# A change to a kernel

A Trainium2 kernel in raw Bass. Each change is traced through the code before it is run; then its result is given, and at the end why.

## The kernel

This version passes the check below. Parts that the changes do not touch are left out, as marked.

~~~python
import math
from collections import deque
from contextlib import ExitStack
import concourse.bass as bass
from concourse import mybir
class Item:
    def __init__(self, at, per, c, total):
        self.at, self.per, self.c, self.total = at, per, c, total
        self.index = c if at is None else at * per + c
    def of(self, ring, passes=0):
        slot = self.c % ring
        n = self.c // ring + passes * len(range(slot, self.total, ring))
# ... lines 13 to 17 left out
def run_steps(eng, per_turn, stages):
    def events(turn):
        found = []
        for order, (lag, stage, items, total, lo, hi) in enumerate(stages):
# ... lines 22 to 26 left out
    def run(turn, at):
        for _, order, i, _ in events(turn):
            lag, stage, items, total, lo, hi = stages[order]
# ... lines 30 to 33 left out
    first = min((s[0] + s[4]) // s[2] for s in stages)
    end = max(-(-(s[0] + s[5]) // s[2]) for s in stages)
    kinds = [([(p, o) for p, o, _, _ in events(t)], any(e[3] for e in events(t))) for t in range(first, end)]
    t = first
    while t < end:
# ... lines 39 to 41 left out
        if stretch >= 3 and t > 0:
            with eng.Fori(t, t + stretch) as at:
                run(t, at)
        else:
            for s in range(t, t + stretch):
                run(s, None)
        t += stretch
class Plan:
# ... lines 50 to 56 stand in the diff
            return n_nodes * (min(max(rank, 0.0), n_edges) / n_edges) ** 2
        def most(count):
# ... lines 59 to 105 stand in the diff
                n = min(4, self.tiles_of[i] - t)
                q = len(self.quads)
                self.quads.append((i, self.slot_of[i] + t, t, n))
                for u in range(n):
                    lo, hi = self.bands[self.slot_of[i] + t + u]
                    for b in range(lo // block, -(-hi // block)):
                        p0, p1 = (max(lo, b * block) - b * block) // slabs, (min(hi, (b + 1) * block) - b * block) // slabs
                        use.append((place[b], q, u, b, p0, p1 - p0))
        self.last_pair, self.first_use, self.last_use = [0] * len(self.quads), [blocks] * len(self.quads), [0] * len(self.quads)
        for m, (pos, q, u, b, p0, pw) in enumerate(sorted(use)):
            self.pairs.append((q, u, b, p0, pw))
            self.pairs_at[pos].append(m)
            self.last_pair[q] = m
# ... lines 119 to 134 stand in the diff
                self.runs[-1][2] += 1
            else:
                self.runs.append([i, b, 1])
        self.hots, self.hot_of, open_at = [], [], {}
        for m, (q, u, b, p0, pw) in enumerate(self.pairs):
            h = open_at.get((q, u))
            if h is not None and self.hots[h][3] + pw <= part:
                self.hot_of.append((h, self.hots[h][3]))
# ... lines 143 to 148 left out
class Count:
    def __init__(self):
        self.n = 0
    def up(self, by=1):
        self.n += by
        return self.n
def gnn_kernel(nc, x, src, dst, edge_attr, w0, b0, g0, be0, w1, b1, g1, be1, mw1, mb1, mw2, mb2, out):
    fp32, fp16, bf16, i32 = mybir.dt.float32, mybir.dt.float16, mybir.dt.bfloat16, mybir.dt.int32
# ... lines 157 to 160 left out
    ds = bass.ds
    N, D = x.shape
    E = src.shape[0]
    P, S = 128, 8
    BLOCK = P * S
# ... lines 166 to 168 left out
    U = 4
    GROUP = P * U
# ... lines 171 to 173 left out
    WIDE = D + 1
    SPARE = PADDED
    COLS = BLOCKS * S
    HALF = COLS // 2
    EPS = 1e-5
    HS = S // 2 * D
    HB = BLOCK // 2
# ... lines 181 to 184 left out
    BATCHES = -(-BLOCKS // 4)
    X_RING, Y_RING, HOTS, QUADS, ATTRS, ROWS_P = 10, 10, 6, 12, 5, 4
    HIGHS = 5
    CHUNK = 24
# ... lines 189 to 195 stand in the diff
    CHUNKS = [(t, min(CHUNK, TILES - t), S * max(hi - lo for lo, hi in plan.spans[t:t + CHUNK]))
              for t in range(0, TILES, CHUNK)]
    HOT_COLS = max(c for _, _, c in CHUNKS)
# ... lines 199 to 204 stand in the diff
    accum_d, accum_w = (nc.dram_tensor(n, (PADDED + GROUP, w), fp32, kind="Internal").ap()
                        for n, w in (("accum_d", D), ("accum_w", WIDE)))
# ... lines 207 to 212 stand in the diff
    def wide(t, w):
        return t[:, 0:S * w].rearrange("p (s d) -> p s d", s=S)
    def row(v):
        return v.rearrange("(a d) -> a d", a=1)
# ... lines 217 to 220 left out
    def groups(lag, stage):
        return (lag, stage, 4, GROUPS, 0, GROUPS)
    def behind(r, lead):
# ... lines 224 to 226 left out
        def blocks(d, stage, lo=0, hi=BLOCKS):
# ... lines 228 to 239 left out
    with ctx:
        held.append(ctx)
        def sb(name, shape, dt=fp32):
            return held[-1].enter_context(nc.sbuf_tensor(name, shape, dt))
        def sbs(name, n, shape, dt=fp32):
            return [sb(f"{name}{i}_", shape, dt) for i in range(n)]
        def sem(name):
            return held[-1].enter_context(nc.semaphore(name))
        def sems(name, n):
            return [sem(f"{name}{i}") for i in range(n)]
        in_band = sb("in_band", [1, 1], i32)
        ps = [ctx.enter_context(nc.psum_tensor(f"ps{i}", [P, 2, 512], fp32)) for i in range(4)]
# ... lines 252 to 257 stand in the diff
        applied, cols_done, scales_done, spread_done = (
# ... lines 259 to 265 stand in the diff
            held.append(fast)
            ident_f = sb("ident_f", [P, P])
# ... lines 268 to 285 left out
            with early:
                held.append(early)
                ones = sb("ones", [P, P])
                edge_rows, edge_rowsf = sb("edge_rows", [P, 4, P], i32), sb("edge_rowsf", [P, 4, P])
                base_node = sb("base_node", [P, TILES])
                e_part, e_high, e_low, e_rel = (
                    sb(n, [P, TILES], i32) for n in ("e_part", "e_high", "e_low", "e_rel"))
# ... lines 293 to 296 left out
                zeros_b = sb("zeros_b", [P, HALF], fp16)
# ... lines 298 to 304 stand in the diff
                above, within = sb("above", [P, SLOTS]), sb("within", [P, SLOTS])
                fits, deg_sum = sb("fits", [P, 1]), sb("deg_sum", [P, 1])
# ... lines 307 to 311 left out
            z_f = sbs("z_f", 2, [P, BLOCK])
            attr_f = sbs("attr_f", ATTRS, [P, 4 * D])
# ... lines 314 to 317 left out
            quad_in, attr_in, out_stored = sems("quad_in", QUADS), sems("attr_in", ATTRS), sems("out_stored", Y_RING)
            self_done, summed_f, skip_done, messages, out_done, quad_split, high_done = (
                sem(n) for n in ("self_done", "summed_f", "skip_done", "messages", "out_done",
                                 "quad_split", "high_done"))
            kept = sems("kept", X_RING)
            x_shifted, gained_f = sem("x_shifted"), sem("gained_f")
            pair_done, hot_ready_f, evicted, projected, tanh_done, normed_f = (
                sem(n) for n in ("pair_done", "hot_ready_f", "evicted", "projected", "tanh_done", "normed_f"))
# ... lines 326 to 329 left out
        with general:
# ... lines 331 to 358 left out
            place = sb("place", [P, GROUP])
            before = sb("before", [P, U, GROUP], bf16)
# ... lines 361 to 389 left out
            mean2_b, mdiff_b, m2sum_b, mdiff2_b, var_b, rstd_b, ln_b_b = (
# ... lines 391 to 404 stand in the diff
            part_taken = sems("part_taken", 2)
            hot_used = sems("hot_used", 2)
# ... lines 407 to 415 stand in the diff
            d_ab = sem("d_ab")
# ... lines 417 to 430 left out
        def all_done(eng, ring_sems, total, passes, value):
            for j, s in enumerate(ring_sems):
                eng.wait_ge(s, value * passes * len(range(j, total, len(ring_sems))))
        def block_cols(i):
            return slice(i * S, (i + 1) * S)
        def slabs(t, w):
# ... lines 437 to 446 left out
        def stored_before(stage, n):
            blocks = sum(min(4, BLOCKS - 4 * m) for m in range(n % 3, BATCHES, 3))
# ... lines 449 to 464 left out
        def quad_landed(layer, q):
            slot, n = quad_slot(layer, q)
# ... lines 467 to 470 left out
        def high_free(eng, turn):
            if turn >= HIGHS:
                b_layer, b_q = divmod(turn - HIGHS, QUAD_N)
                eng.wait_ge(pair_done, b_layer * PAIRS + plan.last_pair[b_q] + 1)
        def hot_view(slot, pw):
            return hot[slot][:, 0:S * pw].rearrange("e (s p) -> e s p", p=pw)
        def prologue_sync(sp):
            sp.dma_start(edge_rows[:, 0:3, :], dst[0:WHOLE * P].rearrange("(g p e) -> p g e", p=P, e=P)).then_inc(lin_in, 16)
            sp.wait_ge(dve_part, TAIL_CLEARED)
            sp.dma_start(edge_rows[0:FULL - WHOLE, 3, :], dst[WHOLE * P:FULL * P].rearrange("(p e) -> p e", e=P)
                         ).then_inc(lin_in, 16)
            sp.dma_start(edge_rows[FULL - WHOLE:FULL - WHOLE + 1, 3, 0:E - FULL * P], row(dst[FULL * P:E])
                         ).then_inc(lin_in, 16)
            for tile, w, b in ((w0a_f, w0, b0), (mw2a_f, mw2, mb2)):
                sp.dma_start(tile[0:D, :], w).then_inc(fast_weights, 16)
                sp.dma_start(tile[D:D + 1, :], row(b)).then_inc(fast_weights, 16)
            sp.dma_start(w1s_f[:, :], w1).then_inc(fast_weights, 16)
            sp.dma_start(w1a_f[D + 2:D + 3, :], row(b1)).then_inc(fast_weights, 16)
            sp.dma_start(mw1s_f[:, :], mw1).then_inc(fast_weights, 16)
            for tile, v in ((mb1s_f, mb1), (g0c_f, g0)):
                sp.dma_start(tile[:, :], v.rearrange("(d a) -> d a", a=1)).then_inc(fast_weights, 16)
# ... lines 492 to 509 stand in the diff
                                 ).then_inc(stored[k // 4 % 3], 16)
# ... lines 511 to 514 left out
        def fast_sync(sp):
            for layer in range(2):
                table_written(sp, layer)
                w = (D + 1, D + 3)[layer]
                table, to, to_w = ((table0, table1, D + 3), (table1, table2, D + 2))[layer]
# ... lines 520 to 543 left out
                for i in range(-3, BLOCKS + lag):
# ... lines 545 to 552 left out
                    if k >= 0:
                        if layer == 0:
                            sp.wait_ge(applied, BLOCKS + k + 1)
                        sp.wait_ge(cols_done, (layer + 1) * BATCHES + k // 4 + 1)
# ... lines 557 to 562 stand in the diff
                    k = i + 3
                    if k >= 4:
# ... lines 565 to 567 left out
                    sp.dma_start(in_f[k % 4][:, 0:S * (D + 2)], rows(table2, plan.at[k])).then_inc(in_ready[k % 4], 16)
                for q in plan.quads_at[i + 2] if 0 <= i + 2 < BLOCKS else ():
# ... lines 570 to 580 stand in the diff
                    parts = parts_at(k)
                    sp.dma_start(rows(out, plan.at[k], parts),
                                 y_f[k % Y_RING][0:parts, :, :].rearrange("p s d -> p (s d)")
                                 ).then_inc(out_stored[k % Y_RING], 16)
# ... lines 585 to 590 stand in the diff
            pool.affine_select(out=ident_f[:, :], in_=ident_f[:, :], compare_op=ALU.not_equal, fill=1.0,
                               base=0, pattern=[[-1, P]], channel_multiplier=1).then_inc(pool_set, 1)
            t = 0
            while t < TILES:
                lo, first = plan.spans[t][0], t
                while t < TILES and plan.spans[t][0] == lo:
                    t += 1
                last = pool.memset(base_node[:, first:t], float(lo * BLOCK))
            last.then_inc(pool_set, 1)
            pool.memset(zeros_b[:, :], 0.0)
            pool.iota(count_p[:, :, :], [[1, P], [0, CHUNK]], base=0, channel_multiplier=0,
# ... lines 602 to 610 stand in the diff
            pool.memset(band_lo[:, :], 0.0)
            pool.memset(band_hi[:, :], 0.0).then_inc(pool_set, 1)
            pool.wait_ge(pool_set, SET_EMPTY)
            bands = sorted(plan.bands.items())
            first = len(bands) // 2
            def set_bands(some):
                for slot, (lo, hi) in some:
                    pool.memset(band_lo[:, slot:slot + 1], float(lo))
                    last = pool.memset(band_hi[:, slot:slot + 1], float(hi))
                if some[-1] == bands[-1]:
                    last.then_inc(pool_set, 1)
# ... lines 622 to 642 left out
        def spread(eng, i):
# ... lines 644 to 650 left out
        def vector_parts(dve):
            step = Count()
# ... lines 653 to 704 left out
            def small0(n, at):
# ... lines 706 to 711 left out
                at = step.up()
# ... lines 713 to 716 left out
                mean_read[id(stat_a[j])] = scales_done, n + 1
                yield True
# ... lines 719 to 725 stand in the diff
                dve.tensor_copy(edge_rowsf[:, :, :], edge_rows[:, :, :]).then_inc(dve_part, 1)
                dve.wait_ge(pool_set, SET_BASES)
                dve.wait_ge(pe_part, TURNED_EDGES)
                dve.tensor_tensor(e_rel[:, :], ps[1][:, 0, 0:TILES], base_node[:, :], ALU.subtract).then_inc(v_step, 1)
                dve.wait_ge(v_step, step.up())
# ... lines 731 to 733 left out
                dve.wait_ge(v_step, step.up())
                dve.tensor_copy(part_h[:, :], e_part[:, :])
                dve.tensor_tensor(col_h[:, :], e_high[:, :], e_low[:, :], ALU.add).then_inc(v_step, 1)
                dve.wait_ge(v_step, step.up())
                dve.wait_ge(pool_set, SET_COUNTS)
# ... lines 739 to 747 left out
                for i, b, n in plan.runs:
                    h, c = divmod(b * S, HALF)
                    last = dve.tensor_scalar(deg_f[:, i * S:(i + n) * S], ps[0][:, h, c:c + n * S], 1.0, None, ALU.add)
                    if i + n in (16, BLOCKS):
                        last.then_inc(dve_part, 1)
            def roots(first, end, known):
# ... lines 754 to 756 left out
                dve.wait_ge(v_step, step.up())
                dve.tensor_tensor(sq_f[:, cols], recip_f[:, cols], recip_f[:, cols], ALU.mult).then_inc(v_step, 1)
                dve.wait_ge(v_step, step.up())
                dve.scalar_tensor_tensor(out=root_f[:, cols], in0=sq_f[:, cols], scalar=-0.5, in1=deg_f[:, cols],
                                         op0=ALU.mult, op1=ALU.mult).then_inc(v_step, 1)
                dve.wait_ge(v_step, step.up())
                dve.scalar_tensor_tensor(out=ds2[:, cols, 0], in0=root_f[:, cols], scalar=1.5, in1=recip_f[:, cols],
                                         op0=ALU.add, op1=ALU.mult).then_inc(v_step, 1)
                dve.wait_ge(v_step, step.up())
                dve.tensor_tensor(ds2[:, cols, 1], ds2[:, cols, 0], deg_f[:, cols], ALU.mult).then_inc(v_step, 1)
                dve.wait_ge(v_step, step.up())
# ... lines 768 to 777 stand in the diff
                dve.tensor_scalar(turn_w1[:, 0:1], g0c_f[:, :], -1.0, None, ALU.mult).then_inc(dve_part, 1)
            def take_w1():
# ... lines 780 to 788 stand in the diff
                dve.tensor_copy(dst_of[:, :], ps[1][:, 0, 0:SLOTS]).then_inc(v_step, 1)
                dve.wait_ge(pe_part, TURNED_SRC)
                dve.tensor_copy(src_of[:, :], ps[1][:, 1, 0:SLOTS])
                dve.wait_ge(v_step, step.up())
                dve.wait_ge(pool_set, SET_BANDS)
                dve.tensor_tensor(above[:, :], dst_of[:, :], band_lo[:, :], ALU.is_ge)
                dve.tensor_tensor(within[:, :], dst_of[:, :], band_hi[:, :], ALU.is_lt).then_inc(v_step, 1)
                dve.wait_ge(v_step, step.up())
                dve.scalar_tensor_tensor(out=above[:, :], in0=above[:, :], scalar=1.0, in1=within[:, :], op0=ALU.mult,
# ... lines 798 to 807 stand in the diff
                    dve.wait_ge(x0_in[n % len(x0_in)], 16 * (n // len(x0_in) * 4 + len(range(4 * n, min(4 * n + 4, BLOCKS)))))
# ... lines 809 to 811 left out
                    if at:
                        waiting.append(small0(n, at))
# ... lines 814 to 816 left out
            def layers():
                def split_quad(layer, q):
                    n, w = plan.quads[q][3], (D + 1, D + 3, D + 2)[layer]
                    g, _ = quad_slot(layer, q)
# ... lines 821 to 837 left out
                def one_hots(layer, i):
                    for m in plan.pairs_at[i]:
                        h, begun = plan.hot_of[m]
                        if begun:
                            continue
                        q, u, first, pw = plan.hots[h]
                        slot, turn = hot_slot(layer, h)
# ... lines 845 to 928 left out
                def take_messages(i):
                    for q in plan.quads_at[i]:
                        n = plan.quads[q][3]
                        g, _ = quad_slot(2, q)
# ... lines 933 to 963 left out
                        skip(i)
# ... lines 965 to 976 stand in the diff
            act.activation(root_f[:, FIRST_COLS:COLS], deg_f[:, FIRST_COLS:COLS], ACT.Sqrt).then_inc(root_known, 1)
            act.activation(deg_copy[:, :], deg_f[:, :], ACT.Identity, accum_out=deg_sum[:, :]).then_inc(deg_summed, 1)
# ... lines 979 to 981 left out
            for i in range(BLOCKS):
                k, n = i % len(x0_f), i // 4
                to = row_slabs(i, D + 1)
# ... lines 985 to 992 left out
                act.activation(to[:, 0:ROWS_P, 0:D], x0_f[k][:, 0:ROWS_P, :], ACT.Relu).then_inc(applied, 1)
        def fast_scalar(act):
# ... lines 995 to 997 left out
            def evict(layer, i):
                w = (D + 1, D + 3, D)[layer]
                done = layer * BLOCKS + i
# ... lines 1001 to 1019 left out
            def scale_rows(i):
                n = i // 4
                to, y = row_slabs(i, D + 3), y_f[i % Y_RING]
# ... lines 1023 to 1079 left out
            def hide(i):
                for h in range(2):
# ... lines 1082 to 1084 left out
                    act.activation(hid_f[i % 2][0:D, h * HB:(h + 1) * HB], ps[2][0:D, h, :], ACT.Relu,
                                   bias=mb1s_f[:, :]).then_inc(hidden_done, 1)
# ... lines 1087 to 1097 left out
        def prologue_tensor(pe):
# ... lines 1099 to 1108 left out
            for m, (t0, n, c) in enumerate(CHUNKS):
# ... lines 1110 to 1112 left out
                for t in range(n):
                    b, e = plan.spans[t0 + t]
                    for h in range(2):
                        lo, hi = max(b * S, h * HALF), min(e * S, (h + 1) * HALF)
# ... lines 1117 to 1124 left out
            pe.wait_ge(counted, SUPERS)
            pe.matmul(ps[2][:, 0, 0:SUPERS], ones[:, :], counts[:, :], start=True, stop=True).then_inc(pe_part, 1)
            pe.wait_ge(dve_part, W1_READY)
            pe.matmul(ps[3][0:2, 0, 0:D], turn_w1[:, :], w1s_f[:, :], start=True, stop=True).then_inc(pe_part, 1)
            pe.wait_ge(dve_part, DST_READY)
            turn(dst_rowsf, 0)
            pe.wait_ge(dve_part, SRC_READY)
            turn(src_rowsf, 1)
# ... lines 1133 to 1138 stand in the diff
                acc = ps[(layer * BLOCKS + i) % 2]
                w = (D + 1, D + 3, D)[layer]
                if layer < 2:
                    earlier = layer * len(range(i % 4, BLOCKS, 4))
                    pe.wait_ge(in_ready[i % 4], 16 * (earlier + i // 4 + 1))
                    own = slabs(in_f[i % 4], w)
# ... lines 1145 to 1154 left out
            def gather_edges(layer, i):
                acc = ps[(layer * BLOCKS + i) % 2]
                w, wide_w = (D, D + 2, D)[layer], (D + 1, D + 3, D + 2)[layer]
                for m in plan.pairs_at[i]:
                    q, u, _, p0, pw = plan.pairs[m]
                    h_n, at = plan.hot_of[m]
                    slot, turn = hot_slot(layer, h_n)
# ... lines 1162 to 1172 left out
            def project(layer, i):
                w = (D + 1, D + 3)[layer]
                to = ps[2 + i % 2]
# ... lines 1176 to 1452 left out
        def general_vector(dve):
# ... lines 1454 to 1502 left out
            def variance(st, m2, md, ms, md2, va, step, src_t, var_ready, passes=0):
                def stage(it):
                    j, _ = it.of(4, passes)
                    s, done = step, 3 * (it.index + passes * BLOCKS)
# ... lines 1507 to 1519 left out
                    dve.scalar_tensor_tensor(out=va[j][:, :], in0=ms[j][:, :], scalar=1.0 / D, in1=md2[j][:, :],
                                             op0=ALU.mult, op1=ALU.add).then_inc(var_ready[j], 1)
# ... lines 1522 to 1536 left out
            def apply0(it):
                j, n = it.of(4)
                dve.wait_ge(c_ab[j], 2 * n + 2)
                for i in range(ROWS_V):
# ... lines 1541 to 1547 stand in the diff
            def one_round(r, lead):
                blocks, halves, at_step = behind(r, lead)
# ... lines 1550 to 1574 left out
                def take_rows(it):
# ... lines 1576 to 1876 left out
        block = ctx.enter_context(nc.Block())
# ... lines 1878 to 1908 left out
def kernel(**inputs):
# ... lines 1910 to 1914 left out
    for name in _INS:
        a = np.ascontiguousarray(inputs[name])
        arrays[f"in_{name}"] = a
        args.append(nc.dram_tensor(f"in_{name}", a.shape, mybir.dt.from_np(a.dtype), kind="ExternalInput").ap())
    x = inputs["x"]
    args.append(nc.dram_tensor("out_0", x.shape, mybir.dt.float32, kind="ExternalOutput").ap())
    gnn_kernel(nc, *args)
    return run_bass_kernel_spmd(nc, [arrays], core_ids=[0]).results[0]["out_0"]
~~~

## The check

Each version is built for the chip and then run in the instruction-level simulator with its race detector on. The run must end, and the outputs must be finite and agree with the reference within bounds. A version can fail by a data race, a semaphore race, a deadlock, NaN or inf, wrong values, a read of memory that it has not written, or a refusal by the build. The simulator fills memory that was never written with NaN and refuses most reads of bytes that still belong to an earlier tile.

## Change 1, to the kernel above

~~~diff
--- before.py
+++ after.py
@@ -50,7 +50,7 @@
     def __init__(self, n_nodes, n_edges, part, slabs):
         block = part * slabs
         blocks = -(-n_nodes // block)
-        z, spread = 4.5, 1500
+        z, heads, run, per, gap, far = 4.5, 7, 24, 4, 470.0, 1400.0
         def before(n):
             return n_edges * math.sqrt(min(n, n_nodes) / n_nodes)
         def node_of(rank):
@@ -59,47 +59,85 @@
             return ((z + math.sqrt(z * z + 4 * max(count + 2, 0))) / 2) ** 2
         def least(count):
             return ((-z + math.sqrt(z * z + 4 * max(count - 2, 0))) / 2) ** 2
-        supers, b = [], 0
-        while b < blocks:
-            e = b + 1
-            while e < blocks and before((e + 1) * block) - before(b * block) <= spread:
+        def share(rank, sign):
+            zz = 25.0
+            r = min(max(rank, 0), n_edges)
+            root = math.sqrt(max(zz * r * (1 - r / n_edges), 0.0) + zz * zz / 4)
+            return min(max((r + zz / 2 + sign * root) / (n_edges + zz), 0.0), 1.0)
+        self.spans = []
+        for first in range(0, n_edges, part):
+            lo = int(n_nodes * share(first - 2, -1) ** 2) // block
+            hi = min(n_nodes - 1, math.ceil(n_nodes * share(min(first + part, n_edges) + 2, 1) ** 2)) // block
+            self.spans.append((lo, hi + 1))
+        chains = [(b, b + 1) for b in range(heads)]
+        while chains[-1][1] < blocks:
+            b = e = chains[-1][1]
+            while e < blocks and (e == b or before(e * block) - before(b * block) < run * part):
                 e += 1
-            supers.append((b, e))
-            b = e
-        self.supers, self.tiles_of, self.slot_of, self.bands = supers, [], [], {}
+            chains.append((b, blocks if blocks - e < 4 else e))
+        self.pins, self.tiles_of, self.slot_of, self.bands, self.behind, self.chain_of = [], [], [], {}, [], []
+        self.supers_of = []
         slot = 0
-        for i, (b, e) in enumerate(supers):
+        for c, (b, e) in enumerate(chains):
             first, stop = b * block, min(e * block, n_nodes)
-            c = before(stop) - before(first)
-            t_n = math.ceil((c + z * math.sqrt(c) + 2) / part)
-            if slot // part != (slot + t_n - 1) // part:
-                slot = -(-slot // part) * part
-            self.tiles_of.append(t_n)
-            self.slot_of.append(slot)
-            for t in range(t_n):
-                if i + 1 < len(supers):
-                    lo = node_of(before(first) + least(part * t))
-                    hi = node_of(before(first) + most(part * t + part - 1)) + 1
-                else:
-                    behind = part * (t_n - t) - 1
-                    lo = node_of(n_edges - most(behind))
-                    hi = node_of(n_edges - least(behind - part + 1)) + 1
-                lo = max(first, int(lo) // (2 * slabs) * 2 * slabs)
-                hi = min(stop, -(-math.ceil(hi) // (2 * slabs)) * 2 * slabs)
-                self.bands[slot + t] = (lo, hi)
-            slot += t_n
+            r0, count = before(first), before(stop) - before(first)
+            step, tiles = (far, 3 * per) if e == b + 1 else (gap, per)
+            pins = [first]
+            while True:
+                n = round(node_of(r0 + len(pins) * step) / (2 * slabs)) * 2 * slabs
+                if before(n) - r0 > count - 0.55 * step:
+                    break
+                pins.append(n)
+            at = [before(n) - r0 for n in pins]
+            begin = [j * tiles for j in range(len(pins))]
+            end = max(begin[j] + math.ceil((count - at[j] + z * math.sqrt(count - at[j]) + 2) / part)
+                      for j in range(len(pins)))
+            begin.append(max(end, begin[-1] + 1))
+            pins.append(stop)
+            self.supers_of.append(list(range(len(self.pins), len(self.pins) + len(pins) - 1)))
+            for j in range(len(pins) - 1):
+                t_n = begin[j + 1] - begin[j]
+                if slot // part != (slot + t_n - 1) // part:
+                    slot = -(-slot // part) * part
+                self.pins.append(pins[j])
+                self.tiles_of.append(t_n)
+                self.slot_of.append(slot)
+                self.behind.append(begin[j] * part)
+                self.chain_of.append(c)
+                for t in range(begin[j], begin[j + 1]):
+                    lo = min(node_of(r0 + at[k] + least(part * (t - begin[k]))) for k in range(j + 1))
+                    hi = min(node_of(r0 + at[k] + most(part * (t - begin[k]) + part - 1)) + 1 for k in range(j + 1))
+                    hi = min(pins[j + 1], -(-math.ceil(hi) // (2 * slabs)) * 2 * slabs)
+                    lo = min(max(first, int(lo) // (2 * slabs) * 2 * slabs), hi - 2 * slabs)
+                    self.bands[slot + t - begin[j]] = (lo, hi)
+                slot += t_n
         self.slots = -(-slot // part) * part
-        self.order, self.at, left, tiles, done = [], [], list(range(len(supers))), 0, 0
+        self.near_end = []
+        for n, t_n in zip(self.pins, self.tiles_of):
+            left = n_edges - before(n)
+            self.near_end.append(left - z * math.sqrt(left) - 2 < part * t_n)
+        wide = part * part
+        self.looked, self.below = [], []
+        for n in self.pins:
+            groups = [(min(lo for lo, _ in some) * block, max(hi for _, hi in some) * block)
+                      for some in (self.spans[t:t + part] for t in range(0, len(self.spans), part))]
+            under = [g for g, (_, hi) in enumerate(groups) if hi <= n]
+            open_ = [g for g, (lo, hi) in enumerate(groups) if lo < n < hi]
+            g0, g1 = (min(open_), max(open_) + 1) if open_ else (len(under) - 1 if under else 0, len(under) if under else 1)
+            self.looked.append((g0, g1))
+            pads = len(groups) * wide - n_edges if g1 == len(groups) else 0
+            self.below.append(g0 * wide + (g1 - g0) * wide / 2 - pads)
+        self.order, self.at, left, tiles, done = [], [], list(range(len(chains))), 0, 0
         total = sum(self.tiles_of)
+        chain_tiles = [sum(self.tiles_of[i] for i in some) for some in self.supers_of]
         while left:
-            i = min(left, key=lambda i: (abs(tiles + self.tiles_of[i] - total * (
-                done + supers[i][1] - supers[i][0]) / blocks), i))
-            left.remove(i)
-            self.order.append(i)
-            tiles, done = tiles + self.tiles_of[i], done + supers[i][1] - supers[i][0]
-            self.at += range(*supers[i])
+            c = min(left, key=lambda c: (abs(tiles + chain_tiles[c] - total * (
+                done + chains[c][1] - chains[c][0]) / blocks), c))
+            left.remove(c)
+            self.order += self.supers_of[c]
+            tiles, done = tiles + chain_tiles[c], done + chains[c][1] - chains[c][0]
+            self.at += range(*chains[c])
         place = {b: i for i, b in enumerate(self.at)}
-        self.first_place = [place[b] for b, _ in supers]
         self.quads, self.pairs, self.pairs_at, use = [], [], [[] for _ in range(blocks)], []
         for i in self.order:
             for t in range(0, self.tiles_of[i], 4):
@@ -119,16 +157,6 @@
             self.first_use[q] = min(self.first_use[q], pos)
             self.last_use[q] = pos
         self.quads_at = [[q for q in range(len(self.quads)) if self.first_use[q] == pos] for pos in range(blocks)]
-        def share(rank, sign):
-            zz = 25.0
-            r = min(max(rank, 0), n_edges)
-            root = math.sqrt(max(zz * r * (1 - r / n_edges), 0.0) + zz * zz / 4)
-            return min(max((r + zz / 2 + sign * root) / (n_edges + zz), 0.0), 1.0)
-        self.spans = []
-        for first in range(0, n_edges, part):
-            lo = int(n_nodes * share(first - 2, -1) ** 2) // block
-            hi = min(n_nodes - 1, math.ceil(n_nodes * share(min(first + part, n_edges) + 2, 1) ** 2)) // block
-            self.spans.append((lo, hi + 1))
         self.runs = []
         for i, b in enumerate(self.at):
             if self.runs and self.runs[-1][1] + self.runs[-1][2] == b and b * slabs != -(-blocks // 2) * slabs and i != 16:
@@ -189,7 +217,7 @@
     assert TAIL_P * S == N - (BLOCKS - 1) * BLOCK and TAIL_E * U == E - (GROUPS - 1) * GROUP
     assert HALF <= 512 and U * WIDE <= 512
     plan = Plan(N, E, P, S)
-    SLOTS, SUPERS, PAIRS, QUAD_N = plan.slots, len(plan.supers), len(plan.pairs), len(plan.quads)
+    SLOTS, SUPERS, PAIRS, QUAD_N = plan.slots, len(plan.pins), len(plan.pairs), len(plan.quads)
     HOT_N = len(plan.hots)
     GROUPS4 = SLOTS // P
     TILES = len(plan.spans)
@@ -199,6 +227,7 @@
     WHOLE = E // P // P * P
     FULL = E // P
     FIRST_COLS = 16 * S
+    LAST_E, APART = 2048, 1 << 17
     assert GROUPS4 == 4 and WHOLE == 3 * P and BLOCKS % 2 == 0 and HALF % S == 0 and SUPERS <= 128 and all(plan.pairs_at) and plan.at.index(BLOCKS - 1) >= X_RING + Y_RING
     table_d, table_w = (nc.dram_tensor(n, (PADDED, w), fp32, kind="Internal").ap()
                         for n, w in (("table_d", D), ("table_w", WIDE)))
@@ -207,6 +236,8 @@
     tables, accums, widths = (table_d, table_w, table_d), (accum_d, accum_w, accum_d), (D, WIDE, D)
     table0, table1, table2 = (nc.dram_tensor(n, (PADDED, w), fp32, kind="Internal").ap()
                               for n, w in (("table0", D + 1), ("table1", D + 3), ("table2", D + 2)))
+    edges = nc.dram_tensor("edges", (2, 4 * P * P), i32, kind="Internal").ap()
+    last_attr = nc.dram_tensor("last_attr", (LAST_E + 2 * GROUP, D), fp32, kind="Internal").ap()
     skip = nc.dram_tensor("skip", (PADDED, D), fp32, kind="Internal").ap()
     def rows(t, blk, parts=P):
         return t[ds(blk * BLOCK, parts * S), :].rearrange("(p s) d -> p (s d)", s=S)
@@ -252,6 +283,7 @@
         ps_turn, ps_sum, ps_out = ps[0], ps[1], (ps[2], ps[3])
         lin_in, fast_weights, dst_in, src_in = sem("lin_in"), sem("fast_weights"), sem("dst_in"), sem("src_in")
         pool_set, pe_part, counted, deg_summed = sem("pool_set"), sem("pe_part"), sem("counted"), sem("deg_summed")
+        edges_kept, attr_kept = sem("edges_kept"), sem("attr_kept")
         dve_part, chunk_ready, chunk_used, root_known, v_step = (
             sem(n) for n in ("dve_part", "chunk_ready", "chunk_used", "root_known", "v_step"))
         stored, x0_in = sems("stored", 3), sems("x0_in", (X_RING + Y_RING) // 4)
@@ -259,7 +291,7 @@
             sem(n) for n in ("applied", "cols_done", "scales_done", "spread_done"))
         TAIL_CLEARED, CLEARED, EDGES_READY, DEG_FIRST, DEG_ALL, STARTS, W1_READY, DST_READY, SRC_READY, FITS, FLAGGED = (
             range(1, 12))
-        SET_ONES, SET_FILL, SET_IDENT, SET_BASES, SET_COUNTS, SET_RANKS, SET_EMPTY, SET_BANDS = range(1, 9)
+        SET_ONES, SET_FILL, SET_IDENT, SET_BASES, SET_COUNTS, SET_CUTS, SET_RANKS, SET_EMPTY, SET_BANDS = range(1, 10)
         TURNED_EDGES, DEG_COUNTED, RANKED, TURNED_W1, TURNED_DST, TURNED_SRC, FITS_SUMMED = range(1, 8)
         fast = ExitStack()
         with fast:
@@ -298,7 +330,13 @@
                 deg_f, root_f, recip_f, sq_f = (sb(n, [P, COLS]) for n in ("deg_f", "root_f", "recip_f", "sq_f"))
                 cuts, counts = sb("cuts", [P, SUPERS]), sb("counts", [P, SUPERS])
                 signs, deg_copy = sbs("signs", 2, [P, 4 * P]), sb("deg_copy", [P, COLS])
-                bound, rank_f = sb("bound", [1, SUPERS]), sb("rank_f", [1, SUPERS])
+                rank_of, tiles_behind, start_lo, start_hi, rank_f, least_f, start_f, held_f, same_f, zero_row = (
+                    sb(n, [1, SUPERS]) for n in ("rank_of", "tiles_behind", "start_lo", "start_hi", "rank_f", "least_f", "start_f",
+                                                 "held_f", "same_f", "zero_row"))
+                same_n = sb("same_n", [1, 1])
+                src_edge, next_edge = sb("src_edge", [P, 4, P], i32), sb("next_edge", [P, 4, P], i32)
+                ahead, ahead_n = sb("ahead", [P, 4 * P]), sb("ahead_n", [P, 1])
+                no_attr = sb("no_attr", [P, 2 * U * D])
                 dst_rows, src_rows = sb("dst_rows", [P, GROUPS4, P], i32), sb("src_rows", [P, GROUPS4, P], i32)
                 dst_rowsf, src_rowsf = sb("dst_rowsf", [P, GROUPS4, P]), sb("src_rowsf", [P, GROUPS4, P])
                 band_lo, band_hi = sb("band_lo", [P, SLOTS]), sb("band_hi", [P, SLOTS])
@@ -391,14 +429,14 @@
                 sbs(n + "_b", 4, [P, S]) for n in ("mean2", "mdiff", "m2sum", "mdiff2", "var", "rstd", "ln_b"))
             edges_in, EDGES_IN_0 = lin_in, 16 * 3
             weights_in, WEIGHTS_IN_0 = fast_weights, 16 * 12
-            spare_zeroed, SPARE_ZEROED_0 = dst_in, 16 * SUPERS
+            spare_zeroed, SPARE_ZEROED_0 = dst_in, 16 * 2 * SUPERS
             consts_ready, CONSTS_READY_0 = deg_summed, 1
             fill, FILL_0 = counted, SUPERS
             ones_ready, ONES_READY_0 = root_known, 2
             index_ready, INDEX_READY_0 = chunk_ready, len(CHUNKS)
             index_step, INDEX_STEP_0 = applied, BLOCKS
             tail_clear, TAIL_CLEAR_0 = chunk_used, len(CHUNKS)
-            w1_ready, W1_READY_0 = src_in, 16 * SUPERS
+            w1_ready, W1_READY_0 = src_in, 16 * 6
             be0_w1, BE0_W1_0 = pe_part, FITS_SUMMED
             hot_ready = sems("hot_ready", 2)
             hot_part_ready = sems("hot_part_ready", 2)
@@ -407,9 +445,8 @@
             deg_ready, DEG_READY_0 = pool_set, SET_BANDS
             deg_root, DEG_ROOT_0 = dve_part, FLAGGED
             newton_step, NEWTON_STEP_0 = cols_done, BATCHES
-            dis_ready = sem("dis_ready")
-            begun = sem("begun")
-            sp_begun = sem("sp_begun")
+            dis_ready, DIS_READY_0 = attr_kept, 16 * 2
+            begun, sp_begun = edges_kept, edges_kept
             c_in, c_scaled, c_turned, c_evicted, c_mm = (
                 sems(n, 2) for n in ("c_in", "c_scaled", "c_turned", "c_evicted", "c_mm"))
             c_step, d_step = sem("c_step"), sem("d_step")
@@ -492,18 +529,36 @@
             sp.dma_start(turn_w1[:, 1:2], be0.rearrange("(d a) -> d a", a=1)).then_inc(fast_weights, 16)
             for tile, v in ((gain1_f, g1), (shift1_f, be1)):
                 sp.dma_start(tile[:, :], row(v).to_broadcast([P, D])).then_inc(fast_weights, 16)
+            for to, v in ((src_edge, src), (next_edge, dst)):
+                k = 1 if v is dst else 0
+                sp.dma_start(to[:, 0:3, :], v[k:k + WHOLE * P].rearrange("(g p e) -> p g e", p=P, e=P)).then_inc(src_in, 16)
+                sp.dma_start(to[0:FULL - WHOLE, 3, :], v[k + WHOLE * P:k + FULL * P].rearrange("(p e) -> p e", e=P)
+                             ).then_inc(src_in, 16)
+                sp.dma_start(to[FULL - WHOLE:FULL - WHOLE + 1, 3, 0:E - FULL * P - k], row(v[k + FULL * P:E])
+                             ).then_inc(src_in, 16)
+            sp.dma_start(last_attr[0:LAST_E, :], edge_attr[E - LAST_E:E, :]).then_inc(attr_kept, 16)
             ring0 = len(x0_f)
             for i in range(BLOCKS + ring0):
+                if i == 8:
+                    sp.wait_ge(lin_in, 16 * 3)
+                    sp.wait_ge(src_in, 16 * 6)
+                    for k, tile in enumerate((edge_rows, src_edge)):
+                        sp.dma_start(edges[k].rearrange("(g p e) -> p g e", p=P, e=P), tile[:, :, :]
+                                     ).then_inc(edges_kept, 16)
+                    sp.wait_ge(pool_set, SET_ONES)
+                    sp.dma_start(last_attr[LAST_E:LAST_E + 2 * GROUP, :].rearrange("(p u) d -> p (u d)", u=2 * U), no_attr[:, :]
+                                 ).then_inc(attr_kept, 16)
                 if i >= ring0:
                     k = i - ring0
                     if k == 0:
+                        sp.wait_ge(edges_kept, 16 * 2)
                         sp.wait_ge(dve_part, STARTS)
                     if k < SUPERS:
                         t_n, slot = plan.tiles_of[k], plan.slot_of[k]
-                        r = sp.value_load(starts[0:1, k:k + 1], min_val=0, max_val=E - P * t_n)
-                        for to, v, landed in ((dst_rows, dst, dst_in), (src_rows, src, src_in)):
+                        r = sp.value_load(starts[0:1, k:k + 1], min_val=0, max_val=E)
+                        for to, n in ((dst_rows, 0), (src_rows, 1)):
                             sp.dma_start(to[slot % P:slot % P + t_n, slot // P, :],
-                                         v[ds(r, P * t_n)].rearrange("(t e) -> t e", e=P)).then_inc(landed, 16)
+                                         edges[n, ds(r, P * t_n)].rearrange("(t e) -> t e", e=P)).then_inc(dst_in, 16)
                     sp.wait_ge(applied, k + 1)
                     sp.wait_ge(cols_done, k // 4 + 1)
                     sp.dma_start(rows(table0, plan.at[k]), row_slabs(k, D + 1).rearrange("p s d -> p (s d)")
@@ -557,6 +612,7 @@
                         sp.dma_start(rows(to, plan.at[k]), row_slabs(k, to_w).rearrange("p s d -> p (s d)")
                                      ).then_inc(stored[k // 4 % 3], 16)
             table_written(sp, 2)
+            sp.wait_ge(attr_kept, 16 * 2)
             r = None
             for i in range(-3, BLOCKS + 4):
                 if i + 3 < BLOCKS:
@@ -570,11 +626,16 @@
                     sup, _, t, n = plan.quads[q]
                     if q >= ATTRS:
                         sp.wait_ge(messages, q - ATTRS + 1)
-                    if t == 0:
-                        r = sp.value_load(starts[0:1, sup:sup + 1], min_val=0, max_val=E - P * plan.tiles_of[sup])
+                    if plan.near_end[sup]:
+                        if t == 0:
+                            r = sp.value_load(starts[0:1, sup:sup + 1], min_val=E - LAST_E, max_val=E)
+                        rows_at = last_attr[ds(r + (t * P - E + LAST_E), n * P), :]
+                    else:
+                        if t == 0:
+                            r = sp.value_load(starts[0:1, sup:sup + 1], min_val=0, max_val=E - P * plan.tiles_of[sup])
+                        rows_at = edge_attr[ds(r + t * P, n * P), :]
                     sp.dma_start(attr_f[q % ATTRS][:, 0:n * D].rearrange("p (u d) -> p u d", u=n),
-                                 edge_attr[ds(r + t * P, n * P), :].rearrange("(u p) d -> p u d", p=P)
-                                 ).then_inc(attr_in[q % ATTRS], 16)
+                                 rows_at.rearrange("(u p) d -> p u d", p=P)).then_inc(attr_in[q % ATTRS], 16)
                 if i - 4 >= 0:
                     k = i - 4
                     sp.wait_ge(out_done, k + 1)
@@ -585,6 +646,7 @@
             for j in range(Y_RING):
                 sp.wait_ge(out_stored[j], 16 * len(range(j, BLOCKS, Y_RING)))
         def prologue_pool(pool):
+            pool.memset(no_attr[:, :], 0.0)
             pool.memset(ones[:, :], 1.0).then_inc(pool_set, 1)
             pool.memset(ident_f[:, :], 0.0).then_inc(pool_set, 1)
             pool.wait_ge(pool_set, SET_FILL)
@@ -602,9 +664,16 @@
                       allow_small_or_imprecise_dtypes=True)
             pool.iota(count_c[:, :, :], [[1, HOT_COLS], [0, CHUNK]], base=0, channel_multiplier=0,
                       allow_small_or_imprecise_dtypes=True).then_inc(pool_set, 1)
-            for i, (t_n, (b, _)) in enumerate(zip(plan.tiles_of, plan.supers)):
-                pool.memset(cuts[:, i:i + 1], 0.5 - b * BLOCK)
-                last = pool.memset(bound[:, i:i + 1], float(E - P * t_n))
+            for i, n in enumerate(plan.pins):
+                last = pool.memset(cuts[:, i:i + 1], 0.5 - n)
+            last.then_inc(pool_set, 1)
+            pool.memset(zero_row[:, :], 0.0)
+            for i, t_n in enumerate(plan.tiles_of):
+                off = plan.behind[i] + plan.chain_of[i] * APART
+                pool.memset(rank_of[:, i:i + 1], plan.below[i] - off)
+                pool.memset(tiles_behind[:, i:i + 1], float(off))
+                pool.memset(start_lo[:, i:i + 1], float(E - LAST_E if plan.near_end[i] else 0))
+                last = pool.memset(start_hi[:, i:i + 1], float(E if plan.near_end[i] else E - P * t_n))
             last.then_inc(pool_set, 1)
             pool.iota(node_at[:, :, :], [[1, S], [S, P]], base=0, channel_multiplier=0,
                       allow_small_or_imprecise_dtypes=True)
@@ -719,7 +788,9 @@
                 batch_free(0, n)
                 dve.tensor_copy(batch_rows(n, D + 1)[:, 0:c, D], ds2[:, cols, 1]).then_inc(cols_done, 1)
             def degrees():
-                dve.memset(edge_rows[:, 3, :], -1).then_inc(dve_part, 1)
+                dve.memset(edge_rows[:, 3, :], -1)
+                dve.memset(src_edge[:, 3, :], 0)
+                dve.memset(next_edge[:, 3, :], N).then_inc(dve_part, 1)
                 dve.memset(dst_rows[:, :, :], -1)
                 dve.memset(src_rows[:, :, :], 0).then_inc(dve_part, 1)
                 dve.wait_ge(lin_in, 16 * 3)
@@ -768,10 +839,25 @@
             def find_starts():
                 dve.wait_ge(pe_part, RANKED)
                 dve.wait_ge(pool_set, SET_RANKS)
-                dve.tensor_scalar(rank_f[:, :], ps[2][0:1, 0, 0:SUPERS], -0.5, float(E - 2 * P * P), ALU.mult, ALU.add
-                                  ).then_inc(v_step, 1)
+                dve.scalar_tensor_tensor(out=rank_f[:, :], in0=ps[2][0:1, 0, 0:SUPERS], scalar=-0.5, in1=rank_of[:, :],
+                                         op0=ALU.mult, op1=ALU.add).then_inc(v_step, 1)
                 dve.wait_ge(v_step, step.up())
-                dve.tensor_tensor(starts[:, :], rank_f[:, :], bound[:, :], ALU.min).then_inc(dve_part, 1)
+                dve.tensor_tensor_scan(least_f[:, :], zero_row[:, :], rank_f[:, :], float(1 << 23), ALU.add, ALU.min
+                                       ).then_inc(v_step, 1)
+                dve.wait_ge(v_step, step.up())
+                dve.tensor_tensor(start_f[:, :], least_f[:, :], tiles_behind[:, :], ALU.add).then_inc(v_step, 1)
+                dve.wait_ge(v_step, step.up())
+                dve.tensor_tensor(held_f[:, :], start_f[:, :], start_lo[:, :], ALU.max).then_inc(v_step, 1)
+                dve.wait_ge(v_step, step.up())
+                dve.tensor_tensor(held_f[:, :], held_f[:, :], start_hi[:, :], ALU.min).then_inc(v_step, 1)
+                dve.wait_ge(v_step, step.up())
+                dve.tensor_copy(starts[:, :], held_f[:, :]).then_inc(dve_part, 1)
+                dve.scalar_tensor_tensor(out=same_f[:, :], in0=held_f[:, :], scalar=0.0, in1=start_f[:, :], op0=ALU.add,
+                                         op1=ALU.is_equal, accum_out=same_n[:, :])
+                dve.wait_ge(src_in, 16 * 6)
+                dve.scalar_tensor_tensor(out=ahead[:, :], in0=edge_rows[:, :, :].rearrange("p g e -> p (g e)"), scalar=0.0,
+                                         in1=next_edge[:, :, :].rearrange("p g e -> p (g e)"), op0=ALU.add,
+                                         op1=ALU.is_le, accum_out=ahead_n[:, :])
             def gain_w1():
                 dve.wait_ge(fast_weights, 16 * 12)
                 dve.tensor_scalar(w1a_f[0:D, :], w1s_f[:, :], g0c_f[:, :], None, ALU.mult)
@@ -780,9 +866,8 @@
                 dve.wait_ge(pe_part, TURNED_W1)
                 dve.tensor_copy(w1a_f[D:D + 2, :], ps[3][0:2, 0, 0:D])
             def take_rows():
-                dve.wait_ge(dst_in, 16 * SUPERS)
+                dve.wait_ge(dst_in, 16 * 2 * SUPERS)
                 dve.tensor_copy(dst_rowsf[:, :, :], dst_rows[:, :, :]).then_inc(dve_part, 1)
-                dve.wait_ge(src_in, 16 * SUPERS)
                 dve.tensor_copy(src_rowsf[:, :, :], src_rows[:, :, :]).then_inc(dve_part, 1)
             def take_edges():
                 dve.wait_ge(pe_part, TURNED_DST)
@@ -798,10 +883,10 @@
                                          op1=ALU.mult, accum_out=fits[:, :]).then_inc(dve_part, 1)
             def raise_flag():
                 dve.wait_ge(pe_part, FITS_SUMMED)
-                dve.tensor_scalar(in_band[:, :], ps[2][0:1, 1, 0:1], float(2 * E + P * COLS), None, ALU.is_equal
+                dve.tensor_scalar(in_band[:, :], ps[2][0:1, 1, 0:1], float(2 * E + P * COLS + SUPERS + 4 * P * P), None, ALU.is_equal
                                   ).then_inc(dve_part, 1)
             asides = {1: lambda: roots(0, FIRST_COLS, 1), 2: find_starts, 7: lambda: roots(FIRST_COLS, COLS, 2),
-                      16: gain_w1, 20: take_w1, 62: take_rows, 66: take_edges, 72: raise_flag}
+                      16: gain_w1, 20: take_w1, 84: take_rows, 88: take_edges, 93: raise_flag}
             def first_pass():
                 for i in range(BLOCKS):
                     k, n = i % len(x0_f), i // 4
@@ -965,12 +1050,12 @@
             return degrees, first_pass, layers
         def prologue_scalar(act):
             act.wait_ge(lin_in, 16 * 3)
-            act.wait_ge(pool_set, SET_RANKS)
-            for i in range(SUPERS):
+            act.wait_ge(pool_set, SET_CUTS)
+            for i, (g0, g1) in enumerate(plan.looked):
                 if i >= 2:
                     act.wait_ge(counted, i - 1)
-                act.activation(signs[i % 2][:, :], edge_rows[:, :, :].rearrange("p g e -> p (g e)"), ACT.Sign,
-                               bias=cuts[:, i:i + 1], accum_out=counts[:, i:i + 1]).then_inc(counted, 1)
+                act.activation(signs[i % 2][:, 0:(g1 - g0) * P], edge_rows[:, g0:g1, :].rearrange("p g e -> p (g e)"),
+                               ACT.Sign, bias=cuts[:, i:i + 1], accum_out=counts[:, i:i + 1]).then_inc(counted, 1)
             act.wait_ge(dve_part, DEG_FIRST)
             act.activation(root_f[:, 0:FIRST_COLS], deg_f[:, 0:FIRST_COLS], ACT.Sqrt).then_inc(root_known, 1)
             act.wait_ge(dve_part, DEG_ALL)
@@ -1133,6 +1218,8 @@
             pe.wait_ge(deg_summed, 1)
             pe.matmul(ps[2][0:1, 1, 0:1], deg_sum[:, :], ones[:, 0:1], start=True, stop=False)
             pe.wait_ge(dve_part, FITS)
+            pe.matmul(ps[2][0:1, 1, 0:1], same_n[:, :], ones[0:1, 0:1], start=False, stop=False)
+            pe.matmul(ps[2][0:1, 1, 0:1], ahead_n[:, :], ones[:, 0:1], start=False, stop=False)
             pe.matmul(ps[2][0:1, 1, 0:1], fits[:, :], ones[:, 0:1], start=False, stop=True).then_inc(pe_part, 1)
         def fast_tensor(pe):
             def gather_own(layer, i):
@@ -1541,7 +1628,7 @@
                     last = dve.tensor_scalar(tanhs[j][:, i, :], x_ring[it.of(8)[0]][:, i, :], ln_a[j][:, i:i + 1],
                                              ln_b[j][:, i:i + 1], ALU.mult, ALU.add)
                 last.then_inc(c_tanh[j], 1)
-            dve.wait_ge(dis_ready, 1)
+            dve.wait_ge(dis_ready, DIS_READY_0 + 1)
             run_steps(dve, 8, [first_blocks(2, scales0), first_blocks(0, stats0), first_blocks(2, apply0)])
             def copy_scaled(to, of):
                 return dve.tensor_scalar(to, of, 1.0, None, ALU.mult)
~~~

### Trace

1. Hunks in order.
- Plan: `supers` becomes chains with pins. `spans` moves up. New `behind`, `chain_of`, `near_end`, `looked`, `below`.
- `SUPERS = len(plan.pins)`; new `LAST_E`, `APART`.
- New DRAM tensors `edges`, `last_attr`; new semaphores `edges_kept`, `attr_kept`; one more `SET_` value.
- New SBUF rows `rank_of` to `zero_row` (but for `rank_f`, which was there before), plus `same_n`, `src_edge`, `next_edge`, `ahead`, `ahead_n`, `no_attr`.
- General-path bases: `SPARE_ZEROED_0`, `W1_READY_0`, `DIS_READY_0`; `begun` and `sp_begun` alias `edges_kept`.
- SP: six edge loads, copies into `edges` and `last_attr`, row loads on `dst_in` alone, attribute reads by `near_end`.
- Pool: `no_attr`, cuts, rank rows.
- DVE: three memsets, scan and clamps in `find_starts`, `take_rows`, flag constant, asides at 84, 88, 93.
- ACT: signs over `looked` groups. PE: two more matmuls. General: the `dis_ready` wait.

2. Sizes. `WHOLE == 3 * P`, an aside at 93 and `HALF <= 512` fit N = 100000 and E = 50000. Then BLOCKS = 98, TAIL_P*8 = 672, TAIL_E*4 = 336, and all divide. These sizes are inferred, not printed.

3. Do the new tail loads race with their memsets? The DVE clears `edge_rows`, `src_edge` and `next_edge` at group 3, with the increment on the third. The Trainium skill (PSUM page) calls the VectorE queue strict FIFO and says engine-attached updates fire on completion. SP waits for `TAIL_CLEARED` before its tail DMAs and all six new loads. `next_edge` takes 79 tail values and keeps N in the cell for the last edge. The count of `is_le` is 65536 for sorted dst, as the flag expects. Closed.

4. Are the new DRAM tensors written before they are read? At i == 8, SP waits lin_in 48 and src_in 96, then issues two copies, bringing `edges_kept` to 32. `x0_f` has ring length X_RING + Y_RING = 20 if it matches five batch semaphores; k = 0 then comes at i = 20, after i == 8, and waits 32. `no_attr` is set ahead of `ones` on Pool, and SP waits `SET_ONES`. `last_attr` reads wait `attr_kept` 32. The wait on completion counts is what the skill's DMA page asks for. Closed.

5. Bounds. An `edges` read ends at most at 50000 + 128*18, below 65536. `last_attr` has 3072 rows. With r = E the offset is 2048, leaving eight tiles; a chain end takes about six or seven. Closed.

6. Is the rank arithmetic right? With one group, below = g0*16384 + 8192 - pads and -0.5*sum gives the count below n. Group 3 holds the -1 pads and subtracts 65536 - 50000. The scan computes min(0 + state, rank). The offset of 131072 per chain keeps chains apart: 18 chains stay below 2^23. Each dependent DVE step waits `v_step`. `starts` reads the clamped row. The new PE operands `same_n` and `ahead_n` precede FITS on the DVE queue. Closed.

7. How many pins exist? before(m blocks) = 5059.64*sqrt(m).
- Head block 0: count 5059.6, limit 4289.6, ranks 0, 1400, 2800, 4200 give 4 pins.
- Heads 1 to 6: for block 1, count 2095.8 and limit 1325.8, so 1400 breaks; one pin each. Heads total 10.
- Later chains end at the first e with 3072 or more edges, or at `blocks` if `blocks - e < 4`, as the last one does: 7-11, 11-16, 16-22, 22-29, 29-36, 36-44, 44-53, 53-63, 63-74, 74-85, 85-98. That is eleven.
- First of these: count 3394, limit 3136, 2820 fits and 3290 does not: 7 pins. Shortest, 29-36: count 3110.8, limit 2852.3, 2820 still fits: 7 pins. Longest, 22-29: limit 3256.7, 3290 breaks: 7 pins.
- SUPERS = 10 + 77 = 87, within the assert of 128.

8. Can `take_rows` at 84 be met? It waits `dst_in` at 16 * 2 * 87 = 2784. SP issues the two loads of super k inside the step that then runs `sp.wait_ge(applied, k + 1)` and `sp.wait_ge(cols_done, k // 4 + 1)` before moving on.
- First trip k = 0: loads bring `dst_in` to 32, then `cols_done` 1 is needed.
- Middle trip k = 40: loads to 1312, then `cols_done` 11.
- k = 83: loads to 2688, then `cols_done` 21, batch 20, blocks 80 to 83.
- k = 84: loads to 2720, then `cols_done` 22, batch 21, blocks 84 to 87.
- The loads for k = 85 and 86 (to 2784) lie behind that wait.

9. Who raises `cols_done` to 22? The increment stands at the end of the `small0` body: `batch_free(0, n)` and `dve.tensor_copy(batch_rows(n, D + 1)...).then_inc(cols_done, 1)`. `first_pass` appends `small0(n, at)` to `waiting` for a batch. Its work uses that batch's statistics, so for batch 21 it belongs after block 87. The DVE at aside 84 is still before blocks 85 to 87. It waits for 2784 while SP has issued only 2720 and waits for 22. Neither can advance: a cycle between DVE and SP.

10. Does something break the cycle? No other printed line adds to `dst_in` in the prologue, and `cols_done` is a DVE increment. The old plan under a spread of 1500 gives about 37 supers, with `take_rows` at 62, so it had about 25 blocks of slack; the new count has gone past the aside. The lines that call `asides` inside `first_pass` are left out; the keys read as block indices there.

11. Remaining places. `begun` and `sp_begun` now sit on a semaphore already at 32 without a base constant; their uses are left out, in the general path. `dis_ready` carries its base of 32 in the printed wait. `src_in` ends at 96, matching `W1_READY_0`. Pool set values count to 9 in order. No fault follows from these lines.

12. Weighing. The cycle of steps 8 and 9 holds on every schedule if the sizes are as inferred and the asides run at their block index. It comes in the prologue, before any output. The alias of `begun` is only possible and comes later, if at all. The forecast is a hang, with DVE waiting on `dst_in` and SP on `cols_done`.

Verdict before the run: it deadlocks (chance of passing: 35 in 100).

### Result

The version deadlocked.

~~~text
DeadlockException: Deadlock detected!
simulate(): machine quiescent with 61 timeline(s) still parked — deadlock:
  core 0 I-16020: parked on SemWait { wait: SyncWait { sync_type: semaphore, id: 102, ant_name: Some("dst_in"), wait_mode: sem_ge_imm, wait_value: Some(2784), wait_reg: None }, receive_overhead_ns: 7 }
  core 0 I-1799: parked on SemWait { wait: SyncWait { sync_type: semaphore, id: 123, ant_name: Some("applied"), wait_mode: sem_ge_imm, wait_value: Some(81), wait_reg: None }, receive_overhead_ns: 0 }
  core 0 I-29929: parked on SemWait { wait: SyncWait { sync_type: semaphore, id: 125, ant_name: Some("scales_done"), wait_mode: sem_ge_imm, wait_value: Some(21), wait_reg: None }, receive_overhead_ns: 4 }
[cut]
~~~

## Trying a fix

Steps 8 and 9 found this cycle: `take_rows` at 84 waits `dst_in` 2784, 87 supers by 32. SP stops earlier than predicted, on `applied` 81 at k = 80; `scales_done` 21, batch 20, is also missing. Issuing two supers per step supplies all loads by k = 43.

~~~diff
--- before.py
+++ after.py
@@ -554,7 +554,7 @@
                         sp.wait_ge(edges_kept, 16 * 2)
                         sp.wait_ge(dve_part, STARTS)
-                    if k < SUPERS:
-                        t_n, slot = plan.tiles_of[k], plan.slot_of[k]
-                        r = sp.value_load(starts[0:1, k:k + 1], min_val=0, max_val=E)
+                    for sup in range(2 * k, min(2 * k + 2, SUPERS)):
+                        t_n, slot = plan.tiles_of[sup], plan.slot_of[sup]
+                        r = sp.value_load(starts[0:1, sup:sup + 1], min_val=0, max_val=E)
                         for to, n in ((dst_rows, 0), (src_rows, 1)):
                             sp.dma_start(to[slot % P:slot % P + t_n, slot // P, :],
~~~

SP issues the last row loads before it waits for `applied` 44, and the run already brought it to `applied` 81, so `dst_in` reaches 2784 with no work of blocks 84 onward. The totals, the `STARTS` wait and the destinations stay the same. What remains open lies behind the hang: the flag constant, the space of `last_attr`, and `begun` and `sp_begun` on `edges_kept`, which carries no base. The fix is firm, and these weigh moderately against it. Chance of passing: 77 in 100.

The patched version passed the check.

The run confirms that the printed wait for the last loads can be met once SP has issued them by k = 43; the patched version was not run on a chip. The patch cures the fault. It gives up only the spacing of one super's loads per trip, in the early trips. The `begun` alias is as it was, and this pass does not settle whether a left-out wait uses it.

## Why change 1 failed

A wait for a running total can be met only if no increment that it needs depends on work that the waiting engine does after that wait. SP issues a super's loads in that super's own trip and then waits for block work that needs the DVE. The former plan of about 37 supers with `take_rows` at 62 protected these lines: trip 36 sufficed.

A chip would hang too: the Trainium skill's page on debugging hangs names unsatisfiable semaphore waits as a cause.

The trace in hindsight. The forecast was right. Step 7's 87 pins and step 8's total match the message.

Step 8 lets SP pass trip 80 ("k = 83: loads to 2688"), but it stops there after 2592. Step 9's "SP has issued only 2720 and waits for 22" should read 2592 and `applied` 81. Its "a cycle between DVE and SP" leaves out the wait for `scales_done` 21, which is likely ACT's. Step 12's "SP on `cols_done`" is wrong likewise.

Step 5's "about six or seven" does not fit the one `near_end` super, which has five tiles; its bound of eight still holds. The inferred sizes in step 2 are supported by the 87. Steps 9 and 10 rested on left-out lines for `waiting` and the aside call. Step 11's doubt about `begun` is not settled by these runs; the patched version keeps that alias.

To carry over. When a change multiplies items that one queue issues one per trip, and another engine waits for their total at a fixed trip, find the last trip the issuer can reach while that engine is held, following its waits through third engines as well.
